# A change to a kernel

A Trainium2 kernel in raw Bass. Each change is traced through the code before it is run; then its result is given, and at the end why.

## The inputs

From the reference program:

~~~python
kernel_name = 'mk_adj_resnorm_d4_adj_r2_35c449'
~~~

The reference program's inputs, by name, type and shape:

~~~text
x: float32 [64, 128, 128]
adj: float32 [128, 128]
L0_gnn_W1: float32 [256, 128]
L0_gnn_b1: float32 [256]
L0_gnn_g1: float32 [256]
L0_gnn_be1: float32 [256]
L0_gnn_W2: float32 [128, 256]
L0_gnn_b2: float32 [128]
L0_gnn_g2: float32 [128]
L0_gnn_be2: float32 [128]
L1_gnn_W: float32 [3, 128, 128]
L1_gnn_bias: float32 [128]
L2_gnn_Wg0: float32 [128, 128]
L2_gnn_bg0: float32 [128]
L2_gnn_Wg1: float32 [128, 128]
L2_gnn_bg1: float32 [128]
L2_gnn_Wih: float32 [4, 512, 128]
L2_gnn_Whh: float32 [4, 512, 128]
L2_gnn_bih: float32 [4, 512]
L2_gnn_bhh: float32 [4, 512]
L3_gnn_W_lin: float32 [128, 128]
L3_gnn_W_val: float32 [128, 128]
L3_gnn_a: float32 [4, 32]
L3_gnn_W_out: float32 [128, 128]
L3_gnn_src: int32 [256]
L3_gnn_dst: int32 [256]
~~~

## The kernel

This version passes the check below. Parts that the changes do not touch are left out, as marked.

~~~python
from contextlib import ExitStack
import concourse.bass as bass
from concourse import mybir
ALU = mybir.AluOpType
ACT = mybir.ActivationFunctionType
AX = mybir.AxisListType
F32 = mybir.dt.float32
F32R = mybir.dt.float32r
I32 = mybir.dt.int32
P = 128
NB = 64
TB = 4
TC = TB * P
NT = NB // TB
NE = 256
# ... lines 16 to 21 stand in the diff
GROUPS = 4
GB = NB // GROUPS
GT = GB // TB
EPS = 1e-5
LOG_EPS = 1e-8
SLOPE = 0.2
FAR = -3.0e38
ds = bass.ds
V_B1, V_G1, V_BE1, V_B2, V_G2, V_BE2, V_BG0, V_BG1, V_A, V_BIH, V_BHH, V_ALL = 0, 2, 4, 6, 7, 8, 9, 10, 11, 12, 28, 44
def pipeline(eng, n, stages, straight=0):
    depth = max(delay for delay, _ in stages)
    peel = -(-max(depth + 1, straight) // STEPS) * STEPS
    def step(t):
        for d, stage in stages:
            if 0 <= t - d < n:
# ... lines 37 to 47 stand in the diff
    return not isinstance(t, int) or t >= 2
def tile_of(ap, t):
    return ap[:, ds(t * TC, TC)]
def tile_in(H, at):
    group, quarter = at
    return H[:, ds(group, 1), :, quarter * TB:quarter * TB + TB].rearrange("p o t b -> p (o t) b")
class Scope:
    def __init__(self, nc):
        self.nc, self.ctx, self.n = nc, ExitStack(), 0
# ... lines 57 to 61 left out
    def sb(self, name, shape, dt=F32):
        return self.ctx.enter_context(self.nc.sbuf_tensor(name, shape, dt))
    def ps(self, name, shape=(P, TC)):
        return self.ctx.enter_context(self.nc.psum_tensor(name, list(shape), F32))
    def sem(self, name):
        return self.ctx.enter_context(self.nc.semaphore(name))
class Chain:
    def __init__(self, eng, sem):
        self.eng, self.sem, self.n = eng, sem, 0
    def __call__(self, ins):
        self.n += 1
        ins.then_inc(self.sem, 1)
        self.eng.wait_ge(self.sem, self.n)
class Norm:
    def __init__(self, sc, name, eps):
# ... lines 77 to 80 left out
        self.rs = sc.sb(name + "_rs", [P, 2, TB])
        self.sh = sc.sb(name + "_sh", [P, 2, TB])
        self.eps = eps
        self.stats_done = sc.sem(name + "_stats_done")
        self.var_done = sc.sem(name + "_var_done")
        self.sd_done = sc.sem(name + "_sd_done")
        self.rs_done = sc.sem(name + "_rs_done")
        self.sh_done = sc.sem(name + "_sh_done")
# ... lines 89 to 95 left out
    def root(self, act, t, s):
        act.wait_ge(self.var_done, TB * t + TB)
        act.activation(self.sd[:, s, :], self.mv[:, s, :, 1], ACT.Sqrt, bias=self.eps).then_inc(self.sd_done, 1)
    def shift(self, dve, t, s):
        dve.wait_ge(self.sd_done, t + 1)
        dve.reciprocal(self.rs[:, s, :], self.sd[:, s, :]).then_inc(self.rs_done, 1)
        dve.wait_ge(self.rs_done, t + 1)
        dve.scalar_tensor_tensor(out=self.sh[:, s, :], in0=self.mv[:, s, :, 0], scalar=-1.0, in1=self.rs[:, s, :],
                                 op0=ALU.mult, op1=ALU.mult).then_inc(self.sh_done, 1)
    def apply_act(self, act, z, out, t, s, done):
        act.wait_ge(self.sh_done, t + 1)
        for b in range(TB):
            act.activation(out[:, b, :], z[:, b, :], ACT.Identity, scale=self.rs[:, s, b:b + 1],
                           bias=self.sh[:, s, b:b + 1]).then_inc(done, 1)
    def apply(self, dve, z, out, t, s, done):
        dve.wait_ge(self.sd_done, t + 1)
        dve.reciprocal(self.rs[:, s, :], self.sd[:, s, :]).then_inc(self.rs_done, 1)
        dve.wait_ge(self.rs_done, t + 1)
        for b in range(TB):
            ins = dve.tensor_scalar(out[:, b, :], z[:, b, :], self.mv[:, s, b, 0:1], self.rs[:, s, b:b + 1],
                                    ALU.subtract, ALU.mult)
            ins.then_inc(done, 1)
class SoftmaxBuffers:
    def __init__(self, sc):
        self.eT = sc.sb("eT", [P, NE])
        self.run = sc.sb("run", [P, NE])
        self.both = sc.sb("both", [P, 2, EC, P])
# ... lines 123 to 125 left out
        self.e_in, self.chain, self.r_ok, self.turned, self.both_ok, self.m_ps, self.d_ok, self.ex_ok, self.den_ps = (
            sc.sem(n) for n in ("e_in", "soft_chain", "r_ok", "turned", "both_ok", "m_ps", "d_ok", "ex_ok", "den_ps"))
def wide(ap):
    return ap.rearrange("p c r -> p (c r)")
class Softmax:
    def __init__(self, f, buf, bank, score_rows, log_adj, restart, last_of, same, ident, att):
        self.f, self.buf, self.bank = f, buf, bank
        self.score_rows, self.log_adj, self.restart, self.last_of, self.same, self.ident = score_rows, log_adj, restart, last_of, same, ident
# ... lines 134 to 137 left out
    def scan(self, dve):
        eT = self.buf.eT[:, :]
        dve.wait_ge(self.buf.e_in, 16 * self.f + 16)
        dve.tensor_tensor(eT, eT, self.log_adj[:, :], ALU.add).then_inc(self.buf.chain, 1)
        dve.wait_ge(self.buf.chain, 3 * self.f + 1)
        dve.tensor_tensor_scan(self.buf.run[:, :], self.restart[:, :], eT, FAR, ALU.add, ALU.max).then_inc(self.buf.r_ok, 1)
    def turn(self, pe):
        pe.wait_ge(self.buf.r_ok, self.f + 1)
        for i, rows in enumerate((self.buf.eT, self.buf.run)):
# ... lines 147 to 150 left out
    def copy(self, dve):
        dve.wait_ge(self.buf.turned, self.f + 1)
        dve.tensor_copy(self.buf.both[:, :, :, :].rearrange("p i c r -> p (i c r)"), self.bank[:, :]).then_inc(self.buf.both_ok, 1)
    def over_edges(self, pe, half, table, rows, done):
# ... lines 155 to 158 left out
        ins.then_inc(done, 1)
# ... lines 160 to 162 left out
    def subtract(self, dve):
        dve.wait_ge(self.buf.m_ps, self.f + 1)
        dve.tensor_tensor(wide(self.buf.dE[:, :, :]), wide(self.buf.both[:, 0, :, :]), self.bank[:, 0:EC * P], ALU.subtract).then_inc(self.buf.d_ok, 1)
    def exp(self, act):
        act.wait_ge(self.buf.d_ok, self.f + 1)
        act.activation(wide(self.buf.ex[:, :, :]), wide(self.buf.dE[:, :, :]), ACT.Exp).then_inc(self.buf.ex_ok, 1)
# ... lines 169 to 171 left out
    def divide(self, dve):
# ... lines 173 to 175 left out
        dve.tensor_tensor(self.att, self.buf.ex[:, :, :], self.buf.rd[:, :, :], ALU.mult).then_inc(self.buf.chain, 1)
        dve.wait_ge(self.buf.chain, 3 * self.f + 3)
def at_tiles(steps):
    def stage(t, s, j, at):
        if isinstance(t, int) and t in steps:
            steps[t]()
    return stage
def adj_resnorm_kernel(nc, x, adj, W1, b1, g1, be1, W2, b2, g2, be2, W3, bias3, Wg0, bg0, Wg1, bg1,
# ... lines 184 to 186 left out
    score_rows = nc.dram_tensor("score_rows", [NT, BH, NE], F32, kind="Internal").ap()
    with Scope(nc) as top:
        sb = top.sb
# ... lines 190 to 192 left out
        vec = sb("vec", [P, V_ALL])
        lstm_b = sb("lstm_b", [P, SKIPS * 4])
        adjT = sb("adjT", [P, P])
        hatT = sb("hatT", [P, P])
        W2T = sb("W2T", [P, 2, P])
        W3s = sb("W3s", [P, 3, P])
        bias3_all = sb("bias3_all", [P, P])
        Wg0s = sb("Wg0s", [P, P])
        Wg1s = sb("Wg1s", [P, P])
        B0 = sb("B0", [P, P])
        B1 = sb("B1", [P, P])
# ... lines 204 to 210 stand in the diff
        same = sb("same", [P, EC, NE])
        last_of = sb("last_of", [P, EC, NE])
        restart = sb("restart", [P, NE])
        log_adj = sb("log_adj", [P, NE])
        XS = sb("XS", [P, NB, P])
        WT_hi = sb("WT_hi", [P, 2 * SKIPS - 1, 4 * P], F32R)
        WT_lo = sb("WT_lo", [P, 2 * SKIPS - 1, 4 * P], F32R)
        picked_rows = sb("picked_rows", [P, EC, P])
        dst1h = sb("dst1h", [P, EC, P])
        srcT = sb("srcT", [P, NE])
        A_sb = sb("A_sb", [P, P])
        iota_row = sb("iota_row", [P, NE])
        iota_col = sb("iota_col", [P, EC])
        srow = sb("srow", [P, 2, NE])
# ... lines 225 to 235 left out
        st1 = zero_scope.sb("st1", [P, 2, NT, 6])
        st2 = zero_scope.sb("st2", [P, NT, 6])
# ... lines 238 to 242 left out
        x_in_c = [zero_scope.sem(f"x_in_c{i}") for i in range(2)]
# ... lines 244 to 259 left out
        idx_in, turned_in, w_in = (early.sem(n) for n in ("idx_in", "turned_in", "w_in"))
        lw_in = [early.sem(f"lw_in{i}") for i in range(2)]
        x_in_a = [early.sem(f"x_in_a{i}") for i in range(2)]
        def load_x(sp, xs, x_in, t, s):
            sp.dma_start(xs[:, s, :, :], x_tiles[:, ds(t, 1), :, :].rearrange("n o b d -> n (o b) d")).then_inc(x_in[s], 16)
        with Scope(nc) as sc:
# ... lines 266 to 271 left out
            adj_in, vec_in, w1_in = (sc.sem(n) for n in ("adj_in", "vec_in", "w1_in"))
            ident_ok, adjT_ps, adjT_sb = (sc.sem(n) for n in ("ident_ok", "adjT_ps", "adjT_sb"))
            norm_ok, col_ps, deg_ok, deg_root, scaled_ok, hat_ps = (sc.sem(n) for n in ("norm_ok", "col_ps", "deg_ok", "deg_root", "scaled_ok", "hat_ps"))
            vec_ps, w1_ps = sc.sem("vec_ps"), sc.sem("w1_ps")
            ones_ok, dve_chain, pool_chain = sc.sem("ones_ok"), sc.sem("dve_chain"), sc.sem("pool_chain")
# ... lines 277 to 281 left out
            with nc.Block() as block:
                @block.sync
                def _(sp):
# ... lines 285 to 289 left out
                    sp.dma_start(vrows[V_A:V_A + 1, :], a.rearrange("h d -> (h d)").rearrange("(k p) -> k p", p=P)).then_inc(vec_in, 16)
                    sp.dma_start(vrows[V_BIH:V_BIH + 16, :], bih.rearrange("s (g p) -> (s g) p", p=P)).then_inc(vec_in, 16)
                    sp.dma_start(vrows[V_BHH:V_BHH + 16, :], bhh.rearrange("s (g p) -> (s g) p", p=P)).then_inc(vec_in, 16)
                    for i, v in enumerate((src, dst)):
                        sp.dma_start(idx_col_i[:, i, :], v.rearrange("(c p) -> p c", p=P), allow_slow_non_contiguous=True).then_inc(idx_in, 16)
                        sp.dma_start(idx_row_i[:, i, :], v.rearrange("(o e) -> o e", o=1).broadcast_to([P, NE])).then_inc(idx_in, 16)
# ... lines 296 to 302 left out
                def _(pool):
                    link = Chain(pool, pool_chain)
                    link(pool.memset(ident[:, :], 0.0))
                    pool.affine_select(out=ident[:, :], in_=ident[:, :], compare_op=ALU.not_equal, fill=1.0,
                                       base=0, pattern=[[-1, P]], channel_multiplier=1).then_inc(ident_ok, 1)
                    pool.wait_ge(adjT_sb, 1)
                    for k, (op, base, mult, step) in enumerate(((ALU.is_equal, 0, 1, -1), (ALU.is_gt, 0, 1, -1), (ALU.is_gt, 0, -1, 1))):
                        pool.affine_select(out=splitT[:, k, :], in_=adjT[:, :], compare_op=op, fill=0.0,
                                           base=base, pattern=[[step, P]], channel_multiplier=mult)
                @block.vector
                def _(dve):
# ... lines 314 to 320 stand in the diff
                    link(dve.tensor_tensor(A_norm[:, :], A_sb[:, :], ident[:, :], ALU.add))
                    dve.tensor_tensor(diag_p[:, :], A_norm[:, :], ident[:, :], ALU.mult).then_inc(norm_ok, 1)
                    link(dve.tensor_reduce(deg[:, 0:1], A_norm[:, :], AX.X, ALU.add))
                    dve.wait_ge(norm_ok, 1)
                    link(dve.tensor_reduce(deg[:, 1:2], diag_p[:, :], AX.X, ALU.add))
                    link(dve.tensor_tensor(deg[:, 2:3], deg[:, 0:1], deg[:, 1:2], ALU.subtract))
                    dve.wait_ge(col_ps, 1)
                    link(dve.tensor_tensor(deg[:, 3:4], deg[:, 2:3], pL[:, 0:1], ALU.add))
# ... lines 329 to 332 left out
                    dve.tensor_scalar(scaled[:, :], A_norm[:, :], deg[:, 5:6], None, ALU.mult).then_inc(scaled_ok, 1)
                    dve.wait_ge(w1_ps, 1)
                    link(dve.tensor_copy(W1T_hi[:, :], pW[:, 0:2 * P]))
                    dve.tensor_tensor(W1T_lo[:, :], pW[:, 0:2 * P], W1T_hi[:, :].bitcast(F32), ALU.subtract)
                    dve.wait_ge(hat_ps, 1)
                    dve.tensor_scalar(hatT[:, :], pA[:, P:2 * P], deg[:, 5:6], None, ALU.mult)
                    dve.wait_ge(vec_ps, 1)
                    dve.tensor_copy(vec[:, :], pV[:, 0:V_ALL])
                @block.tensor
                def _(pe):
# ... lines 343 to 346 left out
                    pe.wait_ge(ones_ok, 2)
# ... lines 348 to 364 left out
        with Scope(nc) as sc:
# ... lines 366 to 374 left out
            lower_ok, rank_ok = sc.sem("lower_ok"), sc.sem("rank_ok")
# ... lines 376 to 379 left out
            mix_done, agg_done, low_done, hid_done, hp_done, stat_done, var_done, root_done, chain = (
                sc.sem(n) for n in ("mix_done", "agg_done", "low_done", "hid_done", "hp_done", "stat_done", "var_done_a", "root_done_a", "chain_a"))
            part_ps, lw_hi, part_used, perm_ok, sorted_ps, pool_chain = (
                sc.sem(n) for n in ("part_ps", "lw_hi", "part_used", "perm_ok", "sorted_ps", "pool_chain_a"))
# ... lines 384 to 386 left out
            with nc.Block() as block:
# ... lines 388 to 436 left out
                def _(pe):
                    def turn_weights(t, s, j, at):
                        part = turned_at(t)
                        if part is None:
                            return
                        if part >= 2:
                            pe.wait_ge(part_used, part - 1)
# ... lines 444 to 451 left out
                        else:
                            pe.wait_ge(lw_in[part % 2], 16 * (part // 2))
# ... lines 454 to 486 left out
                def _(act):
                    def lstm_high(t, s, j, at):
                        part = turned_at(t)
                        if part is not None and part >= 2:
                            act.wait_ge(part_ps, part + 1)
                            act.copy(WT_hi[:, part - 2, :], pLW[part % 2][:, :]).then_inc(lw_hi, 1)
                    def copy_mix(t, s, j, at):
# ... lines 494 to 496 left out
                        act.copy(agg_hi[:, s, :], pMix[s][:, :]).then_inc(agg_done, 1)
                    def copy_hidden(t, s, j, at):
                        for k in range(2):
                            act.wait_ge(hid_done, 2 * t + k + 1)
                            act.activation(HP[:, k, ds(t * TC, TC)], pHid[s][k][:, :], ACT.Identity,
                                           bias=vec[:, V_B1 + k:V_B1 + k + 1]).then_inc(hp_done, 1)
                    pipeline(act, NT, [(0, copy_mix), (0, lstm_high), (1, copy_hidden)], straight=12)
                    act.wait_ge(sorted_ps, 1)
                    act.copy(srow[:, :, :], pLW[0][:, :].rearrange("p (i e) -> p i e", i=2))
                    act.copy(scol[:, :, :], pLW[1][:, 0:2 * EC].rearrange("p (c i) -> p c i", i=2))
                    for k in range(2):
                        act.wait_ge(var_done, k + 1)
                        act.activation(aff1[:, k, 0:1], mv1[:, k, 1:2], ACT.Sqrt, bias=eps[:, 0:1]).then_inc(root_done, 1)
                @block.vector
                def _(dve):
                    def take_weights(t, s, j, at):
                        part = turned_at(t)
                        if part is None:
                            return
                        bank = pLW[part % 2]
                        dve.wait_ge(part_ps, part + 1)
                        if part == 0:
                            dve.tensor_copy(W2T[:, :, :].rearrange("p k o -> p (k o)"), bank[:, 0:2 * P])
                            dve.tensor_copy(WQV[:, :], bank[:, 2 * P:4 * P]).then_inc(part_used, 1)
                        elif part == 1:
                            dve.tensor_copy(WoT[:, :], bank[:, 0:P])
                            dve.tensor_scalar(B0[:, :], bank[:, P:2 * P], vec[:, V_BG0:V_BG0 + 1], None, ALU.mult)
                            dve.tensor_scalar(B1[:, :], bank[:, P:2 * P], vec[:, V_BG1:V_BG1 + 1], None, ALU.mult).then_inc(part_used, 1)
                        else:
                            dve.wait_ge(lw_hi, part - 1)
                            dve.tensor_tensor(WT_lo[:, part - 2, :], bank[:, :], WT_hi[:, part - 2, :].bitcast(F32),
                                              ALU.subtract).then_inc(part_used, 1)
                    def count_lower():
                        dve.wait_ge(lower_ok, EC)
# ... lines 531 to 540 stand in the diff
                    def stats(t, s, j, at):
                        for k in range(2):
                            dve.wait_ge(hp_done, 2 * t + k + 1)
                            dve.bn_stats(st1[:, k, ds(t, 1), :].rearrange("p o s -> p (o s)"), HP[:, k, ds(t * TC, TC)]).then_inc(stat_done, 1)
                    pipeline(dve, NT, [(0, low), (0, take_weights), (2, stats), (0, at_tiles({3: vectors, 8: count_lower}))], straight=12)
                    dve.wait_ge(stat_done, 2 * NT)
                    link = Chain(dve, chain)
                    for k in range(2):
                        batchnorm(dve, root_done, var_done, link, st1[:, k, :, :], mv1[:, k, :], aff1[:, k, :],
                                  vec[:, V_G1 + k:V_G1 + k + 1], vec[:, V_BE1 + k:V_BE1 + k + 1], k)
        early.__exit__(None, None, None)
        with Scope(nc) as sc:
            hr = sc.sb("hr", [P, 2, 2, TC])
            less = sc.sb("less", [P, EC, NE])
            less_ok, ends_ok = sc.sem("less_ok"), sc.sem("ends_ok")
            ends = sc.sb("ends", [P, EC])
            is_last = sc.sb("is_last", [P, EC])
            pOut = [sc.ps(f"pOut_b{i}") for i in range(2)]
            pPick = sc.ps("pPick")
            src_ok, picked_ps, pool_chain = sc.sem("src_ok"), sc.sem("picked_ps"), sc.sem("pool_chain_b")
            relu_done, out_done, op_done, stat_done, var_done, root_done, chain = (
                sc.sem(n) for n in ("relu_done", "out_done_b", "op_done", "stat_done_b", "var_done_b", "root_done_b", "chain_b"))
            with nc.Block() as block:
# ... lines 564 to 568 left out
                def _(act):
                    def relu(t, s, j, at):
                        if late(t):
                            act.wait_ge(out_done, t - 1)
                        for k in range(2):
                            act.activation(hr[:, s, k, :], HP[:, k, ds(t * TC, TC)], ACT.Relu, scale=aff1[:, k, 2:3],
                                           bias=aff1[:, k, 3:4]).then_inc(relu_done, 1)
# ... lines 576 to 579 left out
                    act.activation(aff2[:, 0:1], mv2[:, 1:2], ACT.Sqrt, bias=eps[:, 0:1]).then_inc(root_done, 1)
# ... lines 581 to 616 left out
                def _(dve):
                    def copy(t, s, j, at):
                        dve.wait_ge(out_done, t + 1)
                        dve.tensor_scalar(tile_of(OP, t), pOut[s][:, :], vec[:, V_B2:V_B2 + 1], None, ALU.add).then_inc(op_done, 1)
                    def stats(t, s, j, at):
                        dve.wait_ge(op_done, t + 1)
                        dve.bn_stats(st2[:, ds(t, 1), :].rearrange("p o s -> p (o s)"), tile_of(OP, t)).then_inc(stat_done, 1)
                    def count_ends(t, s, j, at):
                        if isinstance(t, int) and t == 6:
                            dve.wait_ge(less_ok, EC)
                            dve.tensor_reduce(ends[:, :], less[:, :, :], AX.X, ALU.add).then_inc(ends_ok, 1)
                    pipeline(dve, NT, [(1, stats), (0, copy), (1, count_ends)], straight=8)
                    dve.wait_ge(stat_done, NT)
# ... lines 630 to 632 left out
        with Scope(nc) as sc:
# ... lines 634 to 641 left out
            pool_chain = sc.sem("pool_chain_c")
# ... lines 643 to 646 left out
            hi_done, lo_done = sc.sem("hi_done_c"), sc.sem("lo_done_c")
            y_done, tr_done, z0_done, x1_done, xb_done, mx_done, mixed_done, prod_done, z1_done, x2_done = (
                sc.sem(n) for n in ("y_done", "tr_done", "z0_done", "x1_done", "xb_done", "mx_done", "mixed_done", "prod_done", "z1_done", "x2_done"))
            with nc.Block() as block:
# ... lines 651 to 658 left out
                def _(pool):
                    def low(t, s, j, at):
                        pool.wait_ge(hi_done, t + 1)
                        pool.tensor_tensor(x1_lo[:, s, :, :], x1[:, s, :, :], x1_hi[:, s, :, :].bitcast(F32), ALU.subtract).then_inc(lo_done, 1)
                    def add_bias(t, s, j, at):
                        pool.wait_ge(x1_done, TB * t + TB)
                        pool.tensor_tensor(XS[:, ds(t * TB, TB), :], x1[:, s, :, :],
                                           bias3_all[:, :].unsqueeze(1).broadcast_to([P, TB, P]), ALU.add).then_inc(xb_done, 1)
# ... lines 667 to 671 left out
                def _(pe):
                    def turn(t, s, j, at):
# ... lines 674 to 678 left out
                        ins.then_inc(tr_done, 1)
# ... lines 680 to 699 left out
                def _(act):
                    def norm_y(t, s, j, at):
                        if late(t):
                            act.wait_ge(tr_done, t - 1)
                        act.activation(yT[:, s, :], tile_of(OP, t), ACT.Identity, scale=aff2[:, 2:3], bias=aff2[:, 3:4]).then_inc(y_done, 1)
                    def high(t, s, j, at):
# ... lines 706 to 708 left out
                        act.copy(x1_hi[:, s, :, :], x1[:, s, :, :]).then_inc(hi_done, 1)
# ... lines 710 to 747 left out
        with Scope(nc) as l2:
            H_hi = l2.sb("H_hi", [P, GROUPS, P, GB], F32R)
            H_lo = l2.sb("H_lo", [P, GROUPS, P, GB], F32R)
            with Scope(nc) as sc:
# ... lines 752 to 768 left out
                with nc.Block() as block:
                    @block.gpsimd
                    def _(pool):
                        def low(t, s, j, at):
# ... lines 773 to 867 left out
            with Scope(nc) as sc:
# ... lines 869 to 880 left out
                TILES_G = [w // tw for w, tw in zip(WINDOWS, TILE_W)]
# ... lines 882 to 904 left out
                def behind(pi, k, step):
# ... lines 906 to 909 left out
                    group, part = divmod(k, TILES_G[pi])
# ... lines 911 to 927 left out
                def over(eng, visit, flush):
                    n = g = l = 0
                    for turns, part in PLAN:
# ... lines 931 to 934 left out
                        def turn(it):
# ... lines 936 to 957 left out
                with nc.Block() as block:
# ... lines 959 to 977 left out
                    def _(act):
                        def gate(ts, i):
# ... lines 980 to 983 left out
                            act.activation(cols(G[:, ts.slot, g, :], ts), cols(pG[ts.slot][g], ts),
                                           ACT.Tanh if g == G_ else ACT.Sigmoid,
                                           bias=lstm_b[:, 4 * ts.pi + g:4 * ts.pi + g + 1]).then_inc(gate_sb, 1)
# ... lines 987 to 1000 left out
                    def _(dve):
                        def finish(ts):
# ... lines 1003 to 1005 left out
                            dve.tensor_tensor(h, cols(G[:, ts.slot, O, :], ts), cols(G[:, ts.slot, G_, :], ts), ALU.mult).then_inc(h_done, 1)
# ... lines 1007 to 1011 left out
                        def visit(ts, prev):
                            i_, f_, g_ = (cols(G[:, ts.slot, g, :], ts) for g in (I, F, G_))
                            cell = cols(S_c[:, ts.place, :], ts)
                            if ts.step:
                                dve.wait_ge(cell_done, ts.n)
                                dve.wait_ge(gate_sb, ts.g + 1)
                                dve.tensor_tensor(f_, f_, cell, ALU.mult).then_inc(fc_done, 1)
# ... lines 1019 to 1021 left out
                                dve.tensor_tensor(i_, i_, g_, ALU.mult).then_inc(ig_done, 1)
                                dve.wait_ge(fc_done, ts.l + 1)
                                dve.wait_ge(ig_done, ts.l + 1)
                                dve.tensor_tensor(cell, f_, i_, ALU.add).then_inc(cell_done, 1)
                            else:
                                dve.wait_ge(gate_sb, ts.g + 2)
                                dve.tensor_tensor(cell, i_, g_, ALU.mult).then_inc(cell_done, 1)
# ... lines 1029 to 1032 left out
                    def _(pool):
                        def visit(ts, prev):
                            pool.wait_ge(hi_done, ts.n + 1)
                            h = cols(G[:, ts.slot, O, :], ts)
                            if ts.ends:
                                pool.tensor_tensor(ts.windows(H_lo), h.rearrange("p (w b) -> p w b", b=GB),
                                                   ts.windows(H_hi).bitcast(F32), ALU.subtract).then_inc(lo_done, 1)
                            else:
                                pool.tensor_tensor(cols(S_lo[:, ts.place, :], ts), h, cols(S_hi[:, ts.place, :], ts).bitcast(F32), ALU.subtract).then_inc(lo_done, 1)
                        over(pool, visit, lambda ts: None)
            l3 = Scope(nc)
            l3.__enter__()
# ... lines 1045 to 1074 stand in the diff
                        def whole(t, s, j, at):
# ... lines 1076 to 1090 stand in the diff
                            pe.wait_ge(hs_done, t + 1)
                            if late(t):
                                pe.wait_ge(z_done, t)
                            elif t:
                                pe.wait_ge(z_done, 1)
                            for b in range(TB):
                                ins = pe.transpose(pT[:, P * b:P * b + P], hs[:, s, b, :], ident[:, :])
                            ins.then_inc(tr_done, 1)
                        def turn_x(t, s, j, at):
                            if late(t):
                                pe.wait_ge(x3l_done, t)
# ... lines 1102 to 1115 stand in the diff
                                    pe.matmul(of_b, x3T_hi[:, s, 2 * q + b, :], WQV_lo[:, :], start=False, stop=False)
                                    ins = pe.matmul(of_b, x3T_lo[:, s, 2 * q + b, :], WQV_hi[:, :], start=False, stop=True)
# ... lines 1118 to 1140 stand in the diff
                    @block.scalar
                    def _(act):
                        def root(t, s, j, at):
                            n2.root(act, t, s)
                        def apply2(t, s, j, at):
# ... lines 1146 to 1152 stand in the diff
                                act.wait_ge(qv_ps, 2 * t - 2)
# ... lines 1154 to 1188 stand in the diff
                        def shift2(t, s, j, at):
                            n2.shift(dve, t, s)
                        def x_low(t, s, j, at):
                            dve.wait_ge(x3T_done, t + 1)
# ... lines 1193 to 1215 stand in the diff
                pr = sc.sb("pr", [P, 2, EC, TB, P])
                yT = sc.sb("yT_h", [P, 2, TB, P])
                z3 = sc.sb("z3", [P, 2, TB, P])
                os_ = sc.sb("os_", [P, 2, TB, P])
                n3 = Norm(sc, "n3", eps[:, 0:1])
                pVg = [[sc.ps(f"pVg{i}{c}") for c in range(EC)] for i in range(2)]
                pY = [sc.ps(f"pY{i}") for i in range(2)]
                pZ = sc.ps("pZ")
                soft = Softmax(1, soft_buf, *soft_tables)
                soft_before = Softmax(0, soft_buf, *soft_tables)
                vg_ps, pr_done, y_ps, y_sb, o_ps, z_done, o_done = (
                    sc.sem(n) for n in ("vg_ps", "pr_done", "y_ps", "y_sb", "o_ps", "z_done_h", "o_done"))
                o_out = [sc.sem(f"o_out{i}") for i in range(2)]
                with nc.Block() as block:
                    @block.tensor
                    def _(pe):
                        def gather(t, s, j, at):
                            for c in range(EC):
                                if late(t):
                                    pe.wait_ge(pr_done, EC * t + c - 3)
                                for i, part in enumerate((V_hi, V_lo)):
                                    ins = pe.matmul(pVg[s][c][:, :], dstT[:, P * c:P * c + P], part[:, ds(t * TB, TB), :], start=(i == 0), stop=(i == 1))
                                ins.then_inc(vg_ps, 1)
# ... lines 1239 to 1246 left out
                        def output(t, s, j, at):
                            pe.wait_ge(y_sb, t + 1)
                            if late(t):
                                pe.wait_ge(z_done, t)
                            elif t:
                                pe.wait_ge(z_done, 1)
# ... lines 1253 to 1258 left out
                    def _(act):
                        def copy_y(t, s, j, at):
# ... lines 1261 to 1263 left out
                            act.copy(yT[:, s, :, :], pY[s][:, :].rearrange("p (b d) -> p b d", b=TB)).then_inc(y_sb, 1)
                        def root(t, s, j, at):
                            n3.root(act, t, s)
                        def apply3(t, s, j, at):
                            if late(t):
                                act.wait_ge(o_out[s], 16 * j)
                            n3.apply_act(act, z3[:, s, :, :], os_[:, s, :, :], t, s, o_done)
                        pipeline(act, NT, [(1, copy_y), (3, apply3), (2, root), (0, at_tiles({4: lambda: soft.exp(act)}))], straight=8)
                    @block.vector
                    def _(dve):
                        def weigh(t, s, j, at):
                            for c in range(EC):
# ... lines 1276 to 1278 left out
                                dve.tensor_tensor(pr[:, s, c, :, :].rearrange("p b (h d) -> p (b h) d", h=HEADS),
                                                  pVg[s][c][:, :].rearrange("p (r d) -> p r d", d=HD),
                                                  att[:, c, ds(t * BH, BH)].unsqueeze(2).broadcast_to([P, BH, HD]), ALU.mult).then_inc(pr_done, 1)
                        def stats3(t, s, j, at):
# ... lines 1283 to 1285 left out
                            dve.tensor_tensor(z3[:, s, :, :], pZ[:, :].rearrange("p (b d) -> p b d", b=TB), XS[:, ds(t * TB, TB), :], ALU.add).then_inc(z_done, 1)
                            dve.wait_ge(z_done, t + 1)
                            n3.stats(dve, z3[:, s, :, :], t, s)
                        def shift3(t, s, j, at):
                            n3.shift(dve, t, s)
                        soft_before.divide(dve)
                        pipeline(dve, NT, [(0, weigh), (3, shift3), (2, stats3),
                                           (0, at_tiles({0: lambda: soft.scan(dve), 2: lambda: soft.copy(dve), 4: lambda: soft.subtract(dve), 6: lambda: soft.divide(dve)}))], straight=8)
                    @block.sync
                    def _(sp):
                        def store(t, s, j, at):
# ... lines 1297 to 1303 stand in the diff
                            sp.wait_ge(o_out[s], 16 * (NT // 2))
            l3.__exit__(None, None, None)
_INS = ['x', 'adj', 'L0_gnn_W1', 'L0_gnn_b1', 'L0_gnn_g1', 'L0_gnn_be1', 'L0_gnn_W2', 'L0_gnn_b2', 'L0_gnn_g2',
        'L0_gnn_be2', 'L1_gnn_W', 'L1_gnn_bias', 'L2_gnn_Wg0', 'L2_gnn_bg0', 'L2_gnn_Wg1', 'L2_gnn_bg1', 'L2_gnn_Wih',
        'L2_gnn_Whh', 'L2_gnn_bih', 'L2_gnn_bhh', 'L3_gnn_W_lin', 'L3_gnn_W_val', 'L3_gnn_a', 'L3_gnn_W_out',
        'L3_gnn_src', 'L3_gnn_dst']
def kernel(**inputs):
    import numpy as _np
# ... lines 1312 to 1324 left out
~~~

## The check

Each version is built for the chip and then run in the instruction-level simulator with its race detector on. The run must end, and the outputs must be finite and agree with the reference within bounds. A version can fail by a data race, a semaphore race, a deadlock, NaN or inf, wrong values, a read of memory that it has not written, or a refusal by the build. The simulator fills memory that was never written with NaN and refuses most reads of bytes that still belong to an earlier tile.

## Change 1, to the kernel above

~~~diff
--- before.py
+++ after.py
@@ -16,6 +16,7 @@
 EC = NE // P
 HEADS = 4
 HD = P // HEADS
+HR = 32
 BH = TB * HEADS
 SKIPS = 4
 STEPS = 4
@@ -37,11 +38,12 @@
                 stage(t - d, (t - d) % 2, (t - d) // 2, ((t - d) // GT, (t - d) % GT))
     for t in range(peel):
         step(t)
-    with eng.Fori(peel // STEPS, n // STEPS) as turn:
-        for u in range(STEPS):
-            for d, stage in stages:
-                stage(STEPS * turn + (u - d), (u - d) % 2, STEPS // 2 * turn + (u - d) // 2,
-                      (STEPS // GT * turn + (u - d) // GT, (u - d) % GT))
+    if peel < n:
+        with eng.Fori(peel // STEPS, n // STEPS) as turn:
+            for u in range(STEPS):
+                for d, stage in stages:
+                    stage(STEPS * turn + (u - d), (u - d) % 2, STEPS // 2 * turn + (u - d) // 2,
+                          (STEPS // GT * turn + (u - d) // GT, (u - d) % GT))
     for t in range(n, n + depth):
         step(t)
 def late(t):
@@ -204,7 +206,7 @@
         WQV = sb("WQV", [P, 2 * P])
         WQV_hi, WQV_lo = sb("WQV_hi", [P, 2 * P], F32R), sb("WQV_lo", [P, 2 * P], F32R)
         WoT = sb("WoT", [P, P])
-        a_heads = sb("a_heads", [P, TB, BH])
+        a_heads = sb("a_heads", [P, HR])
         srcdstT = sb("srcdstT", [P, NE], F32R)
         dstT = sb("dstT", [P, NE], F32R)
         src1h = sb("src1h", [P, EC, P])
@@ -314,7 +316,7 @@
                     link = Chain(dve, dve_chain)
                     dve.memset(eps[:, :], EPS)
                     dve.memset(log_eps[:, :], LOG_EPS)
-                    dve.memset(a_heads[:, :, :], 0.0).then_inc(ones_ok, 1)
+                    dve.memset(a_heads[:, :], 0.0).then_inc(ones_ok, 1)
                     dve.memset(ones[:, :], 1.0).then_inc(ones_ok, 1)
                     dve.wait_ge(adj_in, 16)
                     dve.wait_ge(ident_ok, 1)
@@ -531,10 +533,9 @@
                         dve.tensor_reduce(rank[:, :], lower[:, :, :], AX.X, ALU.add).then_inc(rank_ok, 1)
                     def vectors():
                         dve.tensor_tensor(lstm_b[:, :], vec[:, V_BIH:V_BHH], vec[:, V_BHH:V_ALL], ALU.add)
-                        for u in range(TB):
-                            for h in range(HEADS):
-                                rows = slice(HD * h, HD * h + HD)
-                                dve.tensor_copy(a_heads[rows, u, HEADS * u + h:HEADS * u + h + 1], vec[rows, V_A:V_A + 1])
+                        for h in range(HEADS):
+                            rows = slice(HD * h, HD * h + HD)
+                            dve.tensor_copy(a_heads[rows, h:h + 1], vec[rows, V_A:V_A + 1])
                     def low(t, s, j, at):
                         dve.wait_ge(agg_done, t + 1)
                         dve.tensor_tensor(agg_lo[:, s, :], pMix[s][:, :], agg_hi[:, s, :].bitcast(F32), ALU.subtract).then_inc(low_done, 1)
@@ -1045,30 +1046,30 @@
             V_hi, V_lo = (H[:, :, :, :].rearrange("p g t b -> p (g t b)").rearrange("p (b d) -> p b d", d=P) for H in (H_hi, H_lo))
             att = l3.sb("att", [P, EC, NB * HEADS])
             soft_buf = SoftmaxBuffers(l3)
-            sT = l3.sb("sT", [BH, 2, NE])
+            sT = l3.sb("sT", [P, 2, NE])
             s_out = [l3.sem(f"s_out{i}") for i in range(2)]
             soft_tables = (l3.ps("pSoft"), score_rows, log_adj, restart, last_of, same, ident, att)
             with Scope(nc) as sc:
                 hs = sc.sb("hs", [P, 2, TB, P])
                 z2 = sc.sb("z2", [P, 2, TB, P])
                 x3 = sc.sb("x3", [P, 2, TB, P])
-                x3T_hi = sc.sb("x3T_hi", [P, 2, TB, P], F32R)
-                x3T_lo = sc.sb("x3T_lo", [P, 2, TB, P], F32R)
                 x3l_done = sc.sem("x3l_done")
-                Q_hi = sc.sb("Q_hi", [P, 2, TB, P], F32R)
-                Q_lo = sc.sb("Q_lo", [P, 2, TB, P], F32R)
-                V = sc.sb("V", [P, 2, TB, P])
-                L = sc.sb("L", [P, 2, 2, TC])
+                W_hi, W_lo = (W[:, :, :].rearrange("p k c -> p (k c)") for W in (WT_hi, WT_lo))
+                x3T_hi, x3T_lo = (W[:, 0:2 * TC].rearrange("p (s b d) -> p s b d", s=2, b=TB) for W in (W_hi, W_lo))
+                QV_hi, QV_lo = (W[:, 2 * TC:6 * TC].rearrange("p (s q c) -> p s q c", s=2, q=2) for W in (W_hi, W_lo))
+                L_lin = sc.sb("L_lin", [P, 2, 2, TC])
+                L_pos = sc.sb("L_pos", [P, 2, 2, TC])
                 n2 = Norm(sc, "n2", eps[:, 0:1])
                 pT = sc.ps("pT")
                 pX = sc.ps("pX")
                 pQV = [sc.ps(f"pQV{i}") for i in range(2)]
                 pE = [sc.ps(f"pE{i}") for i in range(2)]
                 pS = sc.ps("pS")
-                hs_done, tr_done, z_done, x3_done, kept, trx_done, x3T_done, qv_ps, qv_copied, q_lo, v_lo, e_ps, zs_done, l_done, s_ps, s_sb = (
-                    sc.sem(n) for n in ("hs_done", "tr_done_f", "z_done_f", "x3_done", "kept", "trx_done", "x3T_done", "qv_ps", "qv_copied", "q_lo",
-                                        "v_lo", "e_ps", "zs_done", "l_done", "s_ps", "s_sb"))
+                hs_done, tr_done, z_done, x3_done, x3p_done, kept, trx_done, x3T_done, qv_ps, qv_hi, qv_lo, v_kept, e_ps, lin_done, l_done, s_ps, s_sb = (
+                    sc.sem(n) for n in ("hs_done", "tr_done_f", "z_done_f", "x3_done", "x3p_done", "kept", "trx_done", "x3T_done", "qv_ps", "qv_hi", "qv_lo", "v_kept",
+                                        "e_ps", "lin_done", "l_done", "s_ps", "s_sb"))
                 soft = Softmax(0, soft_buf, *soft_tables)
+                BA = 1
                 with nc.Block() as block:
                     @block.gpsimd
                     def _(pool):
@@ -1076,15 +1077,25 @@
                             if late(t):
                                 pool.wait_ge(tr_done, t - 1)
                             pool.tensor_tensor(hs[:, s, :, :].rearrange("p b t -> p t b"), tile_in(H_hi, at).bitcast(F32), tile_in(H_lo, at).bitcast(F32), ALU.add).then_inc(hs_done, 1)
+                        def apply2(t, s, j, at):
+                            if late(t):
+                                pool.wait_ge(trx_done, t - 1)
+                                pool.wait_ge(kept, t - 1)
+                            pool.wait_ge(n2.sh_done, t + 1)
+                            for b in range(BA, TB):
+                                pool.tensor_scalar(x3[:, s, b, :], z2[:, s, b, :], n2.rs[:, s, b:b + 1], n2.sh[:, s, b:b + 1],
+                                                   ALU.mult, ALU.add).then_inc(x3p_done, 1)
                         def keep(t, s, j, at):
-                            pool.wait_ge(x3_done, TB * t + TB)
+                            pool.wait_ge(x3_done, BA * t + BA)
+                            pool.wait_ge(x3p_done, (TB - BA) * t + (TB - BA))
                             pool.tensor_copy(XS[:, ds(t * TB, TB), :], x3[:, s, :, :]).then_inc(kept, 1)
-                        def v_low(t, s, j, at):
-                            pool.wait_ge(qv_copied, 2 * t + 2)
-                            pool.wait_ge(hs_done, GT * at[0] + GT)
-                            tl = ds(t * TB, TB)
-                            pool.tensor_tensor(V_lo[:, tl, :], V[:, s, :, :], V_hi[:, tl, :].bitcast(F32), ALU.subtract).then_inc(v_lo, 1)
-                        pipeline(pool, NT, [(0, whole), (4, v_low), (2, keep)])
+                        def keep_v(t, s, j, at):
+                            for QV, V_part, done in ((QV_hi, V_hi, qv_hi), (QV_lo, V_lo, qv_lo)):
+                                pool.wait_ge(done, 2 * t + 2)
+                                pool.wait_ge(hs_done, GT * at[0] + GT)
+                                both = QV[:, s, :, :].rearrange("p q (b v d) -> p (q b) v d", b=2, v=2)
+                                pool.tensor_copy(V_part[:, ds(t * TB, TB), :], both[:, :, 1, :].bitcast(F32)).then_inc(v_kept, 1)
+                        pipeline(pool, NT, [(0, whole), (4, keep_v), (1, apply2), (2, keep)], straight=NT)
                     @block.tensor
                     def _(pe):
                         def turn(t, s, j, at):
@@ -1102,14 +1113,17 @@
                             elif t:
                                 pe.wait_ge(x3l_done, 1)
                             for b in range(TB):
-                                pe.wait_ge(x3_done, TB * t + b + 1)
+                                if b < BA:
+                                    pe.wait_ge(x3_done, BA * t + b + 1)
+                                else:
+                                    pe.wait_ge(x3p_done, (TB - BA) * t + (b - BA) + 1)
                                 ins = pe.transpose(pX[:, P * b:P * b + P], x3[:, s, b, :], ident[:, :])
                             ins.then_inc(trx_done, 1)
                         def project(t, s, j, at):
                             pe.wait_ge(x3l_done, t + 1)
                             for q in range(2):
                                 if late(t) or t:
-                                    pe.wait_ge(q_lo, 2 * t + q - 1)
+                                    pe.wait_ge(qv_lo, 2 * t + q - 1)
                                 for b in (0, 1):
                                     of_b = pQV[q][:, 2 * P * b:2 * P * b + 2 * P]
                                     pe.matmul(of_b, x3T_hi[:, s, 2 * q + b, :], WQV_hi[:, :], start=True, stop=False)
@@ -1118,23 +1132,24 @@
                                 ins.then_inc(qv_ps, 1)
                         def gather(t, s, j, at):
                             for q in range(2):
-                                pe.wait_ge(q_lo, 2 * t + q + 1)
+                                pe.wait_ge(qv_lo, 2 * t + q + 1)
                                 if late(t) or t:
                                     pe.wait_ge(l_done, 2 * t + q - 1)
                                 for b in (0, 1):
-                                    for i, part in enumerate((Q_hi, Q_lo)):
-                                        ins = pe.matmul(pE[q][:, NE * b:NE * b + NE], part[:, s, 2 * q + b, :], srcdstT[:, :], start=(i == 0), stop=(i == 1))
+                                    for i, part in enumerate((QV_hi, QV_lo)):
+                                        ins = pe.matmul(pE[q][:, NE * b:NE * b + NE], part[:, s, q, 2 * P * b:2 * P * b + P], srcdstT[:, :], start=(i == 0), stop=(i == 1))
                                 ins.then_inc(e_ps, 1)
                         def score(t, s, j, at):
                             if late(t):
                                 pe.wait_ge(s_sb, t)
                             elif t:
                                 pe.wait_ge(s_sb, 1)
-                            for q in range(2):
-                                pe.wait_ge(l_done, 2 * t + q + 1)
-                                for b in (0, 1):
-                                    u = 2 * q + b
-                                    ins = pe.matmul(pS[0:BH, 0:NE], a_heads[:, u, :], L[:, s, q, NE * b:NE * b + NE], start=(u == 0), stop=(u == TB - 1))
+                            pe.wait_ge(lin_done, 2 * t + 2)
+                            pe.wait_ge(l_done, 2 * t + 2)
+                            for b in range(TB):
+                                for i, L in enumerate((L_lin, L_pos)):
+                                    ins = pe.matmul(pS[HR * b:HR * b + HR, 0:NE], a_heads[:, :], L[:, s, b // 2, NE * (b % 2):NE * (b % 2) + NE],
+                                                    start=(i == 0), stop=(i == 1), tile_position=(0, HR * b))
                             ins.then_inc(s_ps, 1)
                         pipeline(pe, NT, [(1, turn), (4, gather), (2, turn_x), (3, project), (5, score),
                                            (5, at_tiles({13: lambda: soft.turn(pe), 14: lambda: soft.maximum(pe)}))])
@@ -1146,7 +1161,10 @@
                             if late(t):
                                 act.wait_ge(kept, t - 1)
                                 act.wait_ge(trx_done, t - 1)
-                            n2.apply_act(act, z2[:, s, :, :], x3[:, s, :, :], t, s, x3_done)
+                            act.wait_ge(n2.sh_done, t + 1)
+                            for b in range(BA):
+                                act.activation(x3[:, s, b, :], z2[:, s, b, :], ACT.Identity, scale=n2.rs[:, s, b:b + 1],
+                                               bias=n2.sh[:, s, b:b + 1]).then_inc(x3_done, 1)
                         def copy_x(t, s, j, at):
                             act.wait_ge(trx_done, t + 1)
                             if late(t):
@@ -1154,35 +1172,33 @@
                             act.copy(x3T_hi[:, s, :, :], pX[:, :].rearrange("p (b d) -> p b d", b=TB)).then_inc(x3T_done, 1)
                         def high(t, s, j, at):
                             if late(t):
-                                act.wait_ge(v_lo, t - 1)
-                            act.wait_ge(hs_done, GT * at[0] + GT)
+                                act.wait_ge(v_kept, 2 * t - 2)
                             for q in range(2):
                                 act.wait_ge(qv_ps, 2 * t + q + 1)
                                 if late(t):
                                     act.wait_ge(e_ps, 2 * t + q - 3)
-                                both = pQV[q][:, :].rearrange("p (b v d) -> p b v d", b=2, v=2)
-                                act.copy(Q_hi[:, s, 2 * q:2 * q + 2, :], both[:, :, 0, :])
-                                act.copy(V[:, s, 2 * q:2 * q + 2, :], both[:, :, 1, :])
-                                act.copy(V_hi[:, ds(t * TB + 2 * q, 2), :], both[:, :, 1, :]).then_inc(qv_copied, 1)
-                        def scale(t, s, j, at):
+                                act.copy(QV_hi[:, s, q, :], pQV[q][:, :]).then_inc(qv_hi, 1)
+                        def leaky(t, s, j, at):
+                            if late(t):
+                                act.wait_ge(s_ps, t - 1)
                             for q in range(2):
                                 act.wait_ge(e_ps, 2 * t + q + 1)
-                                if late(t):
-                                    act.wait_ge(s_ps, t - 1)
-                                act.mul(L[:, s, q, :], pE[q][:, :], SLOPE).then_inc(zs_done, 1)
+                                act.mul(L_lin[:, s, q, :], pE[q][:, :], SLOPE).then_inc(lin_done, 1)
+                                act.activation(L_pos[:, s, q, :], pE[q][:, :], ACT.Relu, scale=1.0 - SLOPE).then_inc(l_done, 1)
                         def copy_s(t, s, j, at):
                             act.wait_ge(s_ps, t + 1)
                             if late(t):
-                                act.wait_ge(s_out[s], 16 * j)
-                            act.copy(sT[:, s, :], pS[0:BH, 0:NE]).then_inc(s_sb, 1)
-                        pipeline(act, NT, [(4, scale), (1, root), (2, copy_x), (3, high), (1, apply2), (5, copy_s), (5, at_tiles({15: lambda: soft.exp(act)}))])
+                                act.wait_ge(s_out[s], 16 * TB * j)
+                            act.copy(sT[:, s, :], pS[:, 0:NE]).then_inc(s_sb, 1)
+                        pipeline(act, NT, [(4, leaky), (1, root), (2, copy_x), (3, high), (1, apply2), (5, copy_s), (5, at_tiles({15: lambda: soft.exp(act)}))])
                     @block.vector
                     def _(dve):
                         def stats2(t, s, j, at):
                             tl = ds(t * TB, TB)
                             dve.wait_ge(tr_done, t + 1)
                             if late(t):
-                                dve.wait_ge(x3_done, TB * t - TB)
+                                dve.wait_ge(x3_done, BA * t - BA)
+                                dve.wait_ge(x3p_done, (TB - BA) * (t - 1))
                             dve.tensor_tensor(z2[:, s, :, :], pT[:, :].rearrange("p (b d) -> p b d", b=TB), XS[:, tl, :], ALU.add).then_inc(z_done, 1)
                             dve.wait_ge(z_done, t + 1)
                             n2.stats(dve, z2[:, s, :, :], t, s)
@@ -1193,23 +1209,20 @@
                             dve.tensor_tensor(x3T_lo[:, s, :, :], pX[:, :].rearrange("p (b d) -> p b d", b=TB), x3T_hi[:, s, :, :].bitcast(F32), ALU.subtract).then_inc(x3l_done, 1)
                         def low(t, s, j, at):
                             for q in range(2):
-                                both = pQV[q][:, :].rearrange("p (b v d) -> p b v d", b=2, v=2)
-                                dve.wait_ge(qv_copied, 2 * t + q + 1)
-                                dve.tensor_tensor(Q_lo[:, s, 2 * q:2 * q + 2, :], both[:, :, 0, :], Q_hi[:, s, 2 * q:2 * q + 2, :].bitcast(F32), ALU.subtract).then_inc(q_lo, 1)
-                        def leaky(t, s, j, at):
-                            for q in range(2):
-                                dve.wait_ge(zs_done, 2 * t + q + 1)
-                                dve.tensor_tensor(L[:, s, q, :], pE[q][:, :], L[:, s, q, :], ALU.max).then_inc(l_done, 1)
-                        pipeline(dve, NT, [(1, stats2), (4, leaky), (1, shift2), (2, x_low), (3, low),
+                                dve.wait_ge(qv_hi, 2 * t + q + 1)
+                                dve.tensor_tensor(QV_lo[:, s, q, :], pQV[q][:, :], QV_hi[:, s, q, :].bitcast(F32), ALU.subtract).then_inc(qv_lo, 1)
+                        pipeline(dve, NT, [(1, stats2), (1, shift2), (2, x_low), (3, low),
                                             (5, at_tiles({12: lambda: soft.scan(dve), 14: lambda: soft.copy(dve), 15: lambda: soft.subtract(dve)}))])
                     @block.sync
                     def _(sp):
                         def store(t, s, j, at):
                             sp.wait_ge(s_sb, t + 1)
-                            sp.dma_start(score_rows[ds(t, 1), :, :].rearrange("o r e -> (o r) e"), sT[:, s, :]).then_inc(s_out[s], 16)
+                            for b in range(TB):
+                                sp.dma_start(score_rows[ds(t, 1), HEADS * b:HEADS * b + HEADS, :].rearrange("o r e -> (o r) e"),
+                                             sT[HR * b:HR * b + HEADS, s, :]).then_inc(s_out[s], 16)
                         def load_half():
                             for i in range(2):
-                                sp.wait_ge(s_out[i], 16 * (NT // 4))
+                                sp.wait_ge(s_out[i], 16 * TB * (NT // 4))
                             soft.load(sp)
                         pipeline(sp, NT, [(5, at_tiles({11: load_half})), (5, store)])
             with Scope(nc) as sc:
@@ -1297,7 +1310,7 @@
                             sp.wait_ge(o_done, TB * t + TB)
                             sp.dma_start(out_tiles[:, ds(t, 1), :, :].rearrange("n o b d -> n (o b) d"), os_[:, s, :, :]).then_inc(o_out[s], 16)
                         for i in range(2):
-                            sp.wait_ge(s_out[i], 16 * (NT // 2))
+                            sp.wait_ge(s_out[i], 16 * TB * (NT // 2))
                         soft.load(sp)
                         pipeline(sp, NT, [(0, store)])
                         for s in range(2):
~~~

### Trace

1. Inventory, in diff order.
 - `HR = 32`. `pipeline` skips `Fori` when `peel == n`.
 - `a_heads` becomes [P, 32]; its memset and fill in `vectors` change.
 - `sT` becomes [P, 2, NE].
 - `x3T_*` and `QV_*` become views of `WT_hi`/`WT_lo`; `L` splits into `L_lin` and `L_pos`.
 - Semaphores `x3p_done`, `qv_hi`, `qv_lo`, `v_kept` and `lin_done` are new.
 - Pool gains `apply2` and `keep_v`, and runs with `straight=NT`.
 - PE: `turn_x`, `project`, `gather` and `score` (with `tile_position`) change.
 - ACT: `apply2`, `high`, `leaky` and `copy_s` change.
 - DVE: `stats2` and `low` change; `leaky` goes.
 - SP: four stores per tile, and `s_out` waits scaled by TB.

2. Pipeline. NT=16. For pool, depth is 4, so peel = max(5,16) = 16, no `Fori` is emitted, and the tail runs steps 16..19. Every t is an int. The other engines have peel 8, `Fori(2,4)` for steps 8..15, then the tail. No tile is missed or repeated.

3. Views. `WT_hi` is 7*512 = 3584 elements per partition. x3T takes 0:1024 = 2*4*128, and QV takes 1024:3072 = 2*2*512. They are disjoint and in range. Are the LSTM weights still live? They live in `top`, and the printed readers and writers belong to blocks that have ended; nothing in this block reads them under the old name. Each view is written (`copy_x`, `x_low`, `high`, `low`) before it is read, behind `x3T_done`, `x3l_done`, `qv_hi` and `qv_lo`.

4. Space. Removed: x3T_hi, x3T_lo, Q_hi, Q_lo and V, 4 KiB each, 20 KiB in all. Added: one extra 8 KiB L. `sT` keeps its per-partition bytes. Use shrinks. PSUM holds pSoft, pT, pX, pQV×2, pE×2 and pS: 8 banks, as before.

5. QV layout. `project` puts b at columns 256b, Q first and V second. `gather` takes `2*P*b:2*P*b+P`, which is Q. In `keep_v`, `(q b)` merges strides 512 and 256 (512 = 2*256), and v=1 picks V, giving [P,4,128] for batches 2q+b. The destination is tile t's four batches. Shapes agree, and the copied values are already rounded hi and lo parts.

6. Slot reuse of QV. `high(t)` overwrites slot t%2. At t=2 it waits `v_kept` ≥ 2 (both copies of tile 0) and `e_ps` ≥ 1, 2 (gather of tile 0, q=0, 1). DVE's read for tile 0 precedes that gather through `qv_lo`. `low(2)` overwrites QV_lo only after `qv_hi` ≥ 5, so it inherits these waits. At t=15, `v_kept` ≥ 28 covers tiles 0..13.

7. V over H. Does `keep_v` overwrite H data that `whole` still needs? Group g is 128*16 = 2048 elements, exactly tiles 4g..4g+3. The wait `hs_done, GT * at[0] + GT` is 4 for g=0 and 16 for g=3. Tile 0 runs at pool step 4, after whole(3); tile 12 at step 16, after whole(15). The wait removed from `high` guarded ACT's write of V_hi, which no longer exists.

8. x3 split. BA=1: ACT does b=0, pool b=1..3. `turn_x` waits `x3_done` ≥ t+1, then `x3p_done` ≥ 3t+b; for t=0 that is 1, 2, 3, and for t=15, b=3 it is 48. `keep` waits t+1 and 3t+3. Slot reuse in pool `apply2` at t=2 needs `trx_done` ≥ 1 and `kept` ≥ 1. z2, rs and sh are rewritten for tile 2 only after `stats2` sees `x3_done` ≥ 1 and `x3p_done` ≥ 3, so tile 0's reads on both engines are over. All operands of the pool `tensor_scalar` are in SBUF; the Trainium skill bars GPSIMD only from PSUM here. Math: z*rs + sh, the same as Identity with scale and bias.

9. Is there a cycle, given that pool runs `keep_v` ahead of `apply2`? At pool step T, keep_v(T-4) needs DVE low(T-4), DVE step T-1. That step needs turn(T-2), whose hs was written at pool step T-2; stats2(T-2), needing x3p of tile T-4, pool step T-3; and x_low(T-3), needing turn_x(T-3) and hence pool apply2(T-3), step T-2. ACT high(T-4) wants v_kept through tile T-6, step T-2. Every need lies at an earlier pool step.
 Pool apply2(T-1) needs shift2(T-1), then root(T-1), behind ACT leaky(T-4), which needs gather(T-4); that needs low(T-4) from DVE step T-1. None of these wants anything later than whole(T-1) and apply2(T-3) from pool. No cycle.

10. leaky. 0.2z + relu(0.8z) equals z for z>0 and 0.2z otherwise; the matmul sums both parts. L slot: `s_ps` ≥ t-1 covers score(t-2). Score waits `lin_done` and `l_done` ≥ 2t+2. pE: gather(t,q) waits `l_done` ≥ 2t+q-1, the Relu of tile t-1. Does that cover the earlier `mul` read? It is the preceding ACT instruction, and the skill's PSUM page gives ScalarE as strict FIFO. DVE no longer touches pE, so no second reader collides.

11. score. lhsT is [128,32] and the output is partitions 32b..32b+31, so column tile 32b matches `tile_position=(0, HR * b)`. All four have row start 0, so only column tiles differ; the skill's PSUM page lets different column tiles use one bank. `start=True` clears only its own quadrant, and each pair closes before the next. Columns 4..31 of `a_heads` are memset zero, so all 128 rows of pS are finite when `copy_s` reads them. score(t) waits `s_sb` ≥ t, so pS is free.
 The fill `a_heads[rows, h:h+1]` puts head h in column h, giving row 32b+h, stored to score row 4b+h. That equals the old order HEADS*u+h.

12. s_out. Each tile adds 64 to its slot. `copy_s(2)` waits 64 and `copy_s(8)` waits 256. Could tile 8's DMAs help meet the 256 in `load_half`? Tile 8's stores follow copy_s(8), which needs the full 256, so no mixture exists. NT//4 = 4 tiles per slot matches softmax half 0. The final 16*4*8 = 512 is all eight tiles. `load_half` at t=11 is step 16, an int tail step; it runs after stores 0..10.

13. Weighing. The riskiest new access is pool's copy from the shared QV slots into V_hi/V_lo; it is closed by `act.wait_ge(v_kept, 2 * t - 2)` on one side and the `hs_done` wait on the other. What remains open is only builder acceptance of `tile_position` on an fp32 matmul and of the pool `tensor_scalar`; nothing printed speaks against either. The forecast is a pass.

Verdict before the run: it passes the check (chance of passing: 84 in 100).

### Result

The version passed the check.

## Why change 1 passed

A near version failed with a data race:

~~~text
PsumBankConflict: PSUM bank conflict (core 0): DVE READ(pQV) and the earlier Activation READ(pQV) both use PSUM bank 3, partitions 0-31, and nothing orders them: the earlier instruction is Activation instruction #688 and engine DVE is only synchronized with Activation instructions through #687.
Prior Instruction I-7402 : ACT TensorCopy out=[dt.float32r@H_hi_set:[[8192, 128], [1, 512]]] in=[dt.float32@pQV_set+128:[[1024, 128], [256, 4], [1, 128]]]  update:S[v_copied]++1
[cut]
~~~

From that version to this one (the hunks that bear on the fault; 2 others are left out):

~~~diff
--- before.py
+++ after.py
@@ -1054,21 +1054,21 @@
                 z2 = sc.sb("z2", [P, 2, TB, P])
                 x3 = sc.sb("x3", [P, 2, TB, P])
-                x3T_hi = sc.sb("x3T_hi", [P, 2, TB, P], F32R)
-                x3T_lo = sc.sb("x3T_lo", [P, 2, TB, P], F32R)
                 x3l_done = sc.sem("x3l_done")
-                Q_hi = sc.sb("Q_hi", [P, 2, TB, P], F32R)
-                Q_lo = sc.sb("Q_lo", [P, 2, TB, P], F32R)
-                L = sc.sb("L", [P, 2, 2, TC])
+                W_hi, W_lo = (W[:, :, :].rearrange("p k c -> p (k c)") for W in (WT_hi, WT_lo))
+                x3T_hi, x3T_lo = (W[:, 0:2 * TC].rearrange("p (s b d) -> p s b d", s=2, b=TB) for W in (W_hi, W_lo))
+                QV_hi, QV_lo = (W[:, 2 * TC:6 * TC].rearrange("p (s q c) -> p s q c", s=2, q=2) for W in (W_hi, W_lo))
+                L_lin = sc.sb("L_lin", [P, 2, 2, TC])
+                L_pos = sc.sb("L_pos", [P, 2, 2, TC])
                 n2 = Norm(sc, "n2", eps[:, 0:1])
                 pT = sc.ps("pT")
                 pX = sc.ps("pX")
-                pQV = sc.ps("pQV", (P, 2 * TC))
+                pQV = [sc.ps(f"pQV{i}") for i in range(2)]
                 pE = [sc.ps(f"pE{i}") for i in range(2)]
                 pS = sc.ps("pS")
-                hs_done, tr_done, z_done, x3_done, x3p_done, kept, trx_done, x3T_done, qv_ps, q_copied, v_copied, q_lo, v_lo, e_ps, l_done, s_ps, s_sb = (
-                    sc.sem(n) for n in ("hs_done", "tr_done_f", "z_done_f", "x3_done", "x3p_done", "kept", "trx_done", "x3T_done", "qv_ps", "q_copied", "v_copied", "q_lo",
-                                        "v_lo", "e_ps", "l_done", "s_ps", "s_sb"))
+                hs_done, tr_done, z_done, x3_done, x3p_done, kept, trx_done, x3T_done, qv_ps, qv_hi, qv_lo, v_kept, e_ps, lin_done, l_done, s_ps, s_sb = (
+                    sc.sem(n) for n in ("hs_done", "tr_done_f", "z_done_f", "x3_done", "x3p_done", "kept", "trx_done", "x3T_done", "qv_ps", "qv_hi", "qv_lo", "v_kept",
+                                        "e_ps", "lin_done", "l_done", "s_ps", "s_sb"))
                 soft = Softmax(0, soft_buf, *soft_tables)
-                BA = 2
+                BA = 1
                 with nc.Block() as block:
                     @block.gpsimd
@@ -1090,5 +1090,11 @@
                             pool.wait_ge(x3p_done, (TB - BA) * t + (TB - BA))
                             pool.tensor_copy(XS[:, ds(t * TB, TB), :], x3[:, s, :, :]).then_inc(kept, 1)
-                        pipeline(pool, NT, [(0, whole), (1, apply2), (2, keep)], straight=NT)
+                        def keep_v(t, s, j, at):
+                            for QV, V_part, done in ((QV_hi, V_hi, qv_hi), (QV_lo, V_lo, qv_lo)):
+                                pool.wait_ge(done, 2 * t + 2)
+                                pool.wait_ge(hs_done, GT * at[0] + GT)
+                                both = QV[:, s, :, :].rearrange("p q (b v d) -> p (q b) v d", b=2, v=2)
+                                pool.tensor_copy(V_part[:, ds(t * TB, TB), :], both[:, :, 1, :].bitcast(F32)).then_inc(v_kept, 1)
+                        pipeline(pool, NT, [(0, whole), (4, keep_v), (1, apply2), (2, keep)], straight=NT)
                     @block.tensor
                     def _(pe):
@@ -1116,22 +1122,21 @@
                         def project(t, s, j, at):
                             pe.wait_ge(x3l_done, t + 1)
-                            if late(t):
-                                pe.wait_ge(v_lo, t)
-                            elif t:
-                                pe.wait_ge(v_lo, 1)
-                            for b in range(TB):
-                                of_b = pQV[:, 2 * P * b:2 * P * b + 2 * P]
-                                pe.matmul(of_b, x3T_hi[:, s, b, :], WQV_hi[:, :], start=True, stop=False)
-                                pe.matmul(of_b, x3T_hi[:, s, b, :], WQV_lo[:, :], start=False, stop=False)
-                                ins = pe.matmul(of_b, x3T_lo[:, s, b, :], WQV_hi[:, :], start=False, stop=True)
-                            ins.then_inc(qv_ps, 1)
+                            for q in range(2):
+                                if late(t) or t:
+                                    pe.wait_ge(qv_lo, 2 * t + q - 1)
+                                for b in (0, 1):
+                                    of_b = pQV[q][:, 2 * P * b:2 * P * b + 2 * P]
+                                    pe.matmul(of_b, x3T_hi[:, s, 2 * q + b, :], WQV_hi[:, :], start=True, stop=False)
+                                    pe.matmul(of_b, x3T_hi[:, s, 2 * q + b, :], WQV_lo[:, :], start=False, stop=False)
+                                    ins = pe.matmul(of_b, x3T_lo[:, s, 2 * q + b, :], WQV_hi[:, :], start=False, stop=True)
+                                ins.then_inc(qv_ps, 1)
                         def gather(t, s, j, at):
-                            pe.wait_ge(q_lo, t + 1)
                             for q in range(2):
+                                pe.wait_ge(qv_lo, 2 * t + q + 1)
                                 if late(t) or t:
                                     pe.wait_ge(l_done, 2 * t + q - 1)
                                 for b in (0, 1):
-                                    for i, part in enumerate((Q_hi, Q_lo)):
-                                        ins = pe.matmul(pE[q][:, NE * b:NE * b + NE], part[:, s, 2 * q + b, :], srcdstT[:, :], start=(i == 0), stop=(i == 1))
+                                    for i, part in enumerate((QV_hi, QV_lo)):
+                                        ins = pe.matmul(pE[q][:, NE * b:NE * b + NE], part[:, s, q, 2 * P * b:2 * P * b + P], srcdstT[:, :], start=(i == 0), stop=(i == 1))
                                 ins.then_inc(e_ps, 1)
                         def score(t, s, j, at):
@@ -1162,14 +1169,14 @@
                             act.wait_ge(trx_done, t + 1)
                             if late(t):
-                                act.wait_ge(qv_ps, t - 1)
+                                act.wait_ge(qv_ps, 2 * t - 2)
                             act.copy(x3T_hi[:, s, :, :], pX[:, :].rearrange("p (b d) -> p b d", b=TB)).then_inc(x3T_done, 1)
                         def high(t, s, j, at):
-                            act.wait_ge(qv_ps, t + 1)
-                            if late(t):
-                                act.wait_ge(e_ps, 2 * t - 2)
-                            act.wait_ge(hs_done, GT * at[0] + GT)
-                            both = pQV[:, :].rearrange("p (b v d) -> p b v d", b=TB, v=2)
-                            act.copy(Q_hi[:, s, :, :], both[:, :, 0, :]).then_inc(q_copied, 1)
-                            act.copy(V_hi[:, ds(t * TB, TB), :], both[:, :, 1, :]).then_inc(v_copied, 1)
+                            if late(t):
+                                act.wait_ge(v_kept, 2 * t - 2)
+                            for q in range(2):
+                                act.wait_ge(qv_ps, 2 * t + q + 1)
+                                if late(t):
+                                    act.wait_ge(e_ps, 2 * t + q - 3)
+                                act.copy(QV_hi[:, s, q, :], pQV[q][:, :]).then_inc(qv_hi, 1)
                         def leaky(t, s, j, at):
                             if late(t):
@@ -1201,12 +1209,7 @@
                             dve.tensor_tensor(x3T_lo[:, s, :, :], pX[:, :].rearrange("p (b d) -> p b d", b=TB), x3T_hi[:, s, :, :].bitcast(F32), ALU.subtract).then_inc(x3l_done, 1)
                         def low(t, s, j, at):
-                            both = pQV[:, :].rearrange("p (b v d) -> p b v d", b=TB, v=2)
-                            dve.wait_ge(q_copied, t + 1)
-                            if late(t):
-                                dve.wait_ge(e_ps, 2 * t - 2)
-                            dve.tensor_tensor(Q_lo[:, s, :, :], both[:, :, 0, :], Q_hi[:, s, :, :].bitcast(F32), ALU.subtract).then_inc(q_lo, 1)
-                            tl = ds(t * TB, TB)
-                            dve.wait_ge(v_copied, t + 1)
-                            dve.tensor_tensor(V_lo[:, tl, :], both[:, :, 1, :], V_hi[:, tl, :].bitcast(F32), ALU.subtract).then_inc(v_lo, 1)
+                            for q in range(2):
+                                dve.wait_ge(qv_hi, 2 * t + q + 1)
+                                dve.tensor_tensor(QV_lo[:, s, q, :], pQV[q][:, :], QV_hi[:, s, q, :].bitcast(F32), ALU.subtract).then_inc(qv_lo, 1)
                         pipeline(dve, NT, [(1, stats2), (1, shift2), (2, x_low), (3, low),
                                             (5, at_tiles({12: lambda: soft.scan(dve), 14: lambda: soft.copy(dve), 15: lambda: soft.subtract(dve)}))])
~~~

The riskiest place is `pQV`, which ScalarE and VectorE both read. Now `act.copy(QV_hi[:, s, q, :], pQV[q][:, :]).then_inc(qv_hi, 1)` is ScalarE's only read of that bank for a tile. `low` reads it only after `dve.wait_ge(qv_hi, 2 * t + q + 1)`. The next tile's writes wait `qv_lo` ≥ 2(t+1)+q-1 = 2t+q+1, which is this tile's DVE read, and the next ScalarE read waits `qv_ps`. Pool takes V from SBUF afterwards.

The near version made two ScalarE reads of the same banks, Q then V, with an increment each. Its message names the V copy: source offset +128, destination `H_hi`, increment `v_copied`, instruction #688. DVE was synchronized only through #687. The DVE instruction is likely the `Q_lo` subtraction, which waits `q_copied` only; the `V_lo` one waits `v_copied`. Different columns did not help. The message gives the rule, and the Trainium skill's PSUM page agrees: two engines on one bank and quadrant must be ordered, two reads included.

The kernel before change 1 also had several ScalarE copies, but only the last incremented `qv_copied`, so DVE waited behind all of them.

The trace in hindsight. The forecast was right, but no step traced the pair that broke the near version. Step 6 follows the QV buffers in SBUF and step 10 the `pE` banks; ScalarE's and VectorE's reads of `pQV` are never paired.

Step 13 is therefore false in "What remains open is only builder acceptance": the `pQV` order was open too, and the `qv_hi` and `qv_lo` waits close it. The other counts recompute correctly, among them `v_kept` 28, `x3p_done` 48, and `s_out` 256 and 512.

Step 10 leans on FIFO order to cover the `mul` read of `pE`; the checker accepted that. Step 3 could not see the left-out LSTM readers. The pass settles builder acceptance of `tile_position` and the Pool `tensor_scalar`; a chip run was not run.

To carry over. When a PSUM tile's evacuation is split between ScalarE and VectorE, pair every read of each bank and quadrant, not each column range: every read by one engine must be ordered against every read by the other engine of that bank and quadrant.
